# A change to a kernel

A Trainium2 kernel in raw Bass. Each change is traced through the code before it is run; then its result is given, and at the end why.

## The inputs

From the reference program:

~~~python
kernel_name = 'mk_adj_preln_d1_adj_r2_506873'
_drawn_inputs = setup_inputs
def setup_inputs(seed: int=0):
    np.random.seed(seed)
    _w = jnp.asarray
    def _rec_inputs():
        import jax
        import jax.numpy as jnp
        _gk = jax.random.key(seed)
        x = -0.000125 + 0.9999 * jax.random.normal(jax.random.fold_in(_gk, 1), (64, 128, 512), jnp.float32)
        _w = (1.0 + jnp.arange(128, dtype=jnp.float32)) ** (-0.5)
        _w = _w / _w.mean()
        _pij = jnp.clip(0.03125 * _w[:, None] * _w[None, :], 0.0, 1.0)
        _a = jax.random.uniform(jax.random.fold_in(_gk, 2), (128, 128)) < _pij
        adj = _a.astype(jnp.int32)
        return (x, adj)
    x, adj = _rec_inputs()
    def _L0_gnn_setup():
        import jax, jax.numpy as jnp
        import numpy as np
        B, N, E, H = (64, 256, 512, 16)
        DH = E // H
        key = jax.random.key(seed)
        ks = jax.random.split(key, 5)
        x = jax.random.normal(ks[0], (B, N, E), dtype=jnp.float32)
        Wqkv = jax.random.normal(ks[1], (E, 3 * E), dtype=jnp.float32) * 0.02
        bqkv = jnp.zeros((3 * E,), dtype=jnp.float32)
        Wproj = jax.random.normal(ks[2], (E, E), dtype=jnp.float32) * 0.02
        bproj = jnp.zeros((E,), dtype=jnp.float32)
        adj = jax.random.randint(ks[3], (N, N), 0, 2, dtype=jnp.int32)
        return {'x': x, 'Wqkv': Wqkv, 'bqkv': bqkv, 'Wproj': Wproj, 'bproj': bproj, 'adj': adj}
    _L0_gnn_all = _L0_gnn_setup()
    _L0_gnn_in = {k: v for k, v in _L0_gnn_all.items() if k in ('Wqkv', 'bqkv', 'Wproj', 'bproj')}
    del _L0_gnn_all
    return {'x': x, 'adj': adj, 'L0_gnn_Wqkv': _L0_gnn_in['Wqkv'], 'L0_gnn_bqkv': _L0_gnn_in['bqkv'], 'L0_gnn_Wproj': _L0_gnn_in['Wproj'], 'L0_gnn_bproj': _L0_gnn_in['bproj']}
def setup_inputs(seed=0):
    import zlib
    import numpy as np
    out = dict(_drawn_inputs(seed))
    spreads = {'L0_gnn_bqkv': (0.0, 0.1), 'L0_gnn_bproj': (0.0, 0.1)}
    factors = {}
    for name, (base, spread) in spreads.items():
        noise = np.random.default_rng([zlib.crc32(name.encode()), seed]).standard_normal(out[name].shape)
        drawn = base * np.exp(spread * noise) if base else spread * noise
        out[name] = jnp.asarray(drawn.astype(out[name].dtype))
    for name, factor in factors.items():
        out[name] = (out[name] * factor).astype(out[name].dtype)
    return out
~~~

## The kernel

This version passes the check below. Parts that the changes do not touch are left out, as marked.

~~~python
from contextlib import ExitStack
import concourse.bass as bass
from concourse import mybir
F32 = mybir.dt.float32
F32R = mybir.dt.float32r
I32 = mybir.dt.int32
ALU = mybir.AluOpType
ACT = mybir.ActivationFunctionType
AX_X = mybir.AxisListType.X
P = 128
HEADS = 16
EPS = 1e-5
MASKED = 2.0 ** 126
GROUP = 4
QUADRANT = 32
UNROLL = 2
def wait(engine, semaphore, value):
    if isinstance(value, int) and value <= 0:
        return
    engine.wait_ge(semaphore, value)
def graph_attention_block(nc, x, adj, w_qkv, b_qk_columns, b_v_columns, w_proj, b_proj, out):
    BATCHES, N, E = x.shape
    GROUPS = BATCHES // GROUP
    CHUNKS = E // P
    HPC = HEADS // CHUNKS
    DH = E // HEADS
    SCALE = float(DH) ** -0.5
    assert N == P and DH == QUADRANT and CHUNKS == GROUP and GROUPS % UNROLL == 0
    with ExitStack() as ctx:
        def sb(name, shape, dt=F32):
            return ctx.enter_context(nc.sbuf_tensor(name, shape, dt))
        def bank(name):
            return ctx.enter_context(nc.psum_tensor(name, [P, 512], F32))
        def sem(name):
            return ctx.enter_context(nc.semaphore(name))
# ... lines 36 to 39 left out
        bqk = sb("bqk", [P, 2 * CHUNKS])
# ... lines 41 to 45 left out
        x_in = sb("x_in", [P, 2, E])
# ... lines 47 to 52 left out
        q_pairs = sb("q_pairs", [P, 2, CHUNKS, 2, GROUP * N], F32R)
        kt = sb("kt", [P, 2, CHUNKS, GROUP * N])
        v = sb("v", [P, 2 * GROUP, E])
        kdiag_hi = sb("kdiag_hi", [P, CHUNKS, 2, 2, N], F32R)
        kdiag_lo = sb("kdiag_lo", [P, CHUNKS, 2, 2, N], F32R)
# ... lines 58 to 61 left out
        pt = sb("pt", [P, CHUNKS, HPC * N])
        yt_hi = sb("yt_hi", [P, CHUNKS, N], F32R)
        yt_lo = sb("yt_lo", [P, CHUNKS, N], F32R)
        residual = sb("residual", [P, 2, E])
        ps_scores = [bank("ps_scores0"), bank("ps_scores1")]
        ps_pt = [bank("ps_pt0"), bank("ps_pt1")]
        ps_qk = bank("ps_qk")
        ps_vo = bank("ps_vo")
        ps_ht = bank("ps_ht")
        ps_yt = bank("ps_yt")
        def q_bank(attention):
            return ps_qk if attention else ps_scores[0]
        def ht_bank(i, t):
            return (ps_ht, ps_yt, ps_vo, ps_pt[0])[t] if isinstance(i, int) and i == 0 else ps_ht
# ... lines 76 to 81 left out
        zeroed = sem("zeroed")
# ... lines 83 to 89 left out
        stats_ready = sem("stats_ready")
# ... lines 91 to 98 left out
        kt_ready = sem("kt_ready")
        q_in_psum = sem("q_in_psum")
        q_hi_ready = sem("q_hi_ready")
        q_ready = sem("q_ready")
        v_in_psum = sem("v_in_psum")
        v_ready = sem("v_ready")
        kdiag_hi_ready = sem("kdiag_hi_ready")
        kdiag_shifted_ready = sem("kdiag_shifted_ready")
        kdiag_ready = sem("kdiag_ready")
        scores_in_psum = sem("scores_in_psum")
        scores_masked = sem("scores_masked")
# ... lines 110 to 114 left out
        pt_ready = sem("pt_ready")
        pv_done = sem("pv_done")
        yt_hi_ready = sem("yt_hi_ready")
        yt_ready = sem("yt_ready")
        proj_in_psum = sem("proj_in_psum")
        res_biased = sem("res_biased")
        out_ready = sem("out_ready")
        def part(w, n):
            return w[:, :, n * E:(n + 1) * E]
# ... lines 124 to 129 left out
        W_K, W_Q, W_V, W_PROJ = range(4)
        pieces = [(W_K, slice(0, P)), (W_Q, slice(0, P)), (W_V, slice(0, E)),
                  (W_K, slice(P, E)), (W_Q, slice(P, E)), (W_PROJ, slice(0, E))]
        K_FIRST, Q_FIRST, V_ALL, K_REST, Q_REST, PROJ_ALL = range(6)
        adj_int = pt[:, 0, 0:P].bitcast(I32)
        def x_arrival(i, t):
            slot = t % 2
            if isinstance(i, int) and i == 0:
                return (x_in[:, slot, :], x_loaded[slot], 16) if t < 2 else (residual[:, slot, :], early_x_loaded[slot], 16)
            return x_in[:, slot, :], x_loaded[slot], 16 * (2 * i + t // 2)
        HALF = P // 2
        def half(jj):
            return slice(HALF * jj, HALF * (jj + 1))
        def spread(j, shifted):
            quadrant = (j + 2) % 4 if shifted else j
            return slice(QUADRANT * quadrant, QUADRANT * (quadrant + 1)), j // 2, j % 2
        def by_head(tile):
            return tile.rearrange("p (h n) -> p h n", h=HPC)
        def pipeline(engine, step, attention_step):
            first, last = 3, GROUPS - 1
            turns = (last - first + 1) // UNROLL
            for i in range(first):
                for t in range(GROUP):
                    step(i, t, i % 2, i < GROUPS, 1 <= i, 2 <= i, i == 2 and t == 0)
            with engine.Fori(first, first + turns * UNROLL, UNROLL) as base:
                for u in range(UNROLL):
                    for t in range(GROUP):
                        step(base + u, t, (first + u) % 2, True, True, True, False)
            for i in range(first + turns * UNROLL, GROUPS + 1):
                for t in range(GROUP):
                    step(i, t, i % 2, i < GROUPS, True, True, False)
            for t in range(GROUP):
                attention_step(GROUPS + 1, t, (GROUPS + 1) % 2)
        def has_next(i, t):
            return not isinstance(i, int) or 0 <= 4 * (i - 2) + t + 1 < BATCHES
        def group_steps(i, t):
            return 4 * (i - 1) if t < GROUP - 1 else 4 * i
        block = ctx.enter_context(nc.Block())
        @block.sync
        def _(sp):
            def load_x(i, t):
                f = 4 * i + t
                tile, loaded, _ = x_arrival(i, t)
                if not (isinstance(i, int) and i == 0):
                    sp.wait_ge(ht_in_psum, f - 1)
                sp.dma_start(tile, x[bass.ds(f, 1)].rearrange("b n e -> (b n) e")).then_inc(loaded, 16)
            def store(b, slot):
                sp.wait_ge(out_ready, b + 1)
                sp.dma_start(out[bass.ds(b, 1)].rearrange("b n e -> (b n) e"), residual[:, slot, :]).then_inc(stored[slot], 16)
            def load_weights(n):
                source = w_proj if n == W_PROJ else w_qkv[:, (E, 0, 2 * E)[n]:(2 * E, E, 3 * E)[n]]
                sp.dma_start(weights[n][0], source.rearrange("(k p) n -> p k n", p=P)).then_inc(w_loaded[n], 16)
# ... lines 182 to 185 left out
            sp.dma_start(adj_int, adj).then_inc(consts_loaded, 16)
            sp.dma_start(bqk[:, :], b_qk_columns).then_inc(consts_loaded, 16)
            sp.dma_start(bv[:, :], b_v_columns).then_inc(consts_loaded, 16)
            sp.dma_start(out_bias[:, :], b_proj.to_broadcast([P, E])).then_inc(consts_loaded, 16)
            load_weights(W_V)
            load_weights(W_PROJ)
            def step(i, t, par, front, middle, attention, opening):
                slot = t % 2
                if front and not (isinstance(i, int) and i == 0):
                    load_x(i, t)
                if attention:
                    a = 4 * (i - 2) + t
                    earlier = isinstance(i, int) and i == 2 and t < 2
                    if not earlier:
                        store(a - 2, slot)
                        sp.wait_ge(stored[slot], 16 * (2 * (i - 2) + t // 2))
                    sp.dma_start(residual[:, slot, :], x[bass.ds(a, 1)].rearrange("b n e -> (b n) e")).then_inc(res_loaded[slot], 16)
            pipeline(sp, step, lambda i, t, par: step(i, t, par, False, False, True, False))
            for b in (BATCHES - 2, BATCHES - 1):
                store(b, b % 2)
            for slot in range(2):
                sp.wait_ge(stored[slot], 16 * (BATCHES // 2))
        @block.gpsimd
        def _(pool):
            nc.gpsimd.memset(identity[:, :], 0.0).then_inc(zeroed, 1)
            nc.gpsimd.memset(minus_half[:, :], -0.5).then_inc(zeroed, 1)
            pool.wait_ge(zeroed, 2)
            nc.gpsimd.affine_select(out=identity[:, :], in_=identity[:, :], compare_op=ALU.not_equal, fill=1.0, base=0,
                                    pattern=[[-1, P]], channel_multiplier=1).then_inc(identity_ready, 1)
            nc.gpsimd.memset(kdiag_hi[:, :, :, :, :].bitcast(F32), 0.0).then_inc(zeroed, 1)
            nc.gpsimd.memset(kdiag_lo[:, :, :, :, :].bitcast(F32), 0.0).then_inc(zeroed, 1)
            def inverse_std(f, slot):
                pool.wait_ge(eps_added, f + 1)
                nc.gpsimd.tensor_tensor(rstd[:, slot, :], var_eps[:, slot, :], minus_half[:, :], ALU.pow).then_inc(rstd_ready, 1)
            def bias_residual(i, t):
                slot = t % 2
                pool.wait_ge(res_loaded[slot], 16 * (2 * (i - 2) + t // 2 + 1))
                pool.wait_ge(out_bias_ready, 1)
                nc.gpsimd.tensor_tensor(residual[:, slot, :], residual[:, slot, :], out_bias[:, :],
                                        ALU.add).then_inc(res_biased, 1)
            def normalise_probs(a, c):
                pool.wait_ge(inv_sum_ready, 4 * a + c + 1)
                heads = slice(HPC * c, HPC * (c + 1))
                nc.gpsimd.tensor_tensor(by_head(probs[:, c, :]), by_head(probs[:, c, :]),
                                        inv_sum[:, heads].unsqueeze(2).to_broadcast([P, HPC, N]),
                                        ALU.mult).then_inc(probs_ready, 1)
            def step(i, t, par, front, middle, attention, opening):
                a = 4 * (i - 2) + t
                if attention:
                    if not opening:
                        bias_residual(i, t)
                    normalise_probs(a, 0)
                if front:
                    inverse_std(4 * i + t, t % 2)
                if attention:
                    normalise_probs(a, 1)
                    normalise_probs(a, 2)
                    normalise_probs(a, 3)
                    if opening:
                        bias_residual(i, t)
            def attention_step(i, t, par):
                a = 4 * (i - 2) + t
                for c in range(CHUNKS):
                    normalise_probs(a, c)
                bias_residual(i, t)
            pipeline(pool, step, attention_step)
        @block.scalar
        def _(act):
            def split_high(piece):
                n, columns = pieces[piece]
                act.wait_ge(w_loaded[n], 16)
                stage, high, _ = weights[n]
                nc.scalar.activation(high[:, :, columns], stage[:, :, columns], ACT.Copy).then_inc(w_hi_ready, 1)
            def exp_chunk(a, c):
                act.wait_ge(neg_max_ready, 4 * a + c + 1)
                for h in range(HPC * c, HPC * (c + 1)):
                    tile = probs[:, c, N * (h % HPC):N * (h % HPC + 1)]
                    last = nc.scalar.activation(tile, tile, ACT.Exp, bias=neg_max[:, h:h + 1], scale=-1.0, accum_out=row_sum[:, h:h + 1])
                last.then_inc(exp_ready, 1)
            def keep_v(m, i, t, par):
                act.wait_ge(v_in_psum, m + 1)
                wait(act, pv_done, 16 * (i - 2))
                nc.scalar.activation(v[:, GROUP * (1 - par) + t, :], ps_vo[:, :], ACT.Copy).then_inc(v_ready, 1)
            def pt_chunk(a, c):
                act.wait_ge(pt_in_psum, 4 * a + c + 1)
                wait(act, pv_done, 4 * a)
                nc.scalar.activation(pt[:, c, :], ps_pt[c % 2][:, :], ACT.Copy).then_inc(pt_ready, 1)
            def spread_shifted(a, i, t, par, quadrants, first):
                npar, nt = (par if t < 3 else 1 - par, (t + 1) % GROUP)
                if first:
                    wait(act, scores_in_psum, 4 * (a + 1))
                    act.wait_ge(zeroed, 4)
                    act.wait_ge(kt_ready, group_steps(i, t))
                for j in quadrants:
                    rows, jj, block = spread(j, True)
                    nc.scalar.activation(kdiag_hi[rows, :, jj, block, :],
                                         kt[QUADRANT * j:QUADRANT * (j + 1), npar, :, N * nt:N * (nt + 1)],
                                         ACT.Copy).then_inc(kdiag_shifted_ready, 1)
            def yt_high(a):
                act.wait_ge(pv_done, 4 * (a + 1))
                wait(act, proj_in_psum, a)
                nc.scalar.activation(yt_hi[:, :, :], ps_yt[:, :].rearrange("p (c n) -> p c n", c=CHUNKS),
                                     ACT.Copy).then_inc(yt_hi_ready, 1)
            def step(i, t, par, front, middle, attention, opening):
                f, m, a = 4 * i + t, 4 * (i - 1) + t, 4 * (i - 2) + t
                if attention:
                    exp_chunk(a, 0)
                if middle:
                    if isinstance(i, int) and i == 1 and t == 0:
                        act.wait_ge(consts_loaded, 64)
                    act.wait_ge(k_in_psum, m + 1)
                    wait(act, kdiag_ready, 16 * (i - 2))
                    nc.scalar.activation(kt[:, 1 - par, t, :], ps_qk[:, :], ACT.Identity,
                                         bias=bqk[:, CHUNKS + t:CHUNKS + t + 1]).then_inc(kt_ready, 1)
                if attention:
                    exp_chunk(a, 1)
                    exp_chunk(a, 2)
                    exp_chunk(a, 3)
                    pt_chunk(a, 0)
                if has_next(i, t):
                    spread_shifted(a, i, t, par, (0, 1), True)
                if attention:
                    pt_chunk(a, 1)
                if has_next(i, t):
                    spread_shifted(a, i, t, par, (2, 3), False)
                if middle:
                    act.wait_ge(q_in_psum, m + 1)
                    wait(act, scores_in_psum, 16 * (i - 2))
                    for jj in range(2):
                        nc.scalar.activation(q_pairs[half(jj), 1 - par, t, jj, :], q_bank(attention)[half(jj), :], ACT.Identity,
                                             bias=bqk[half(jj), t:t + 1]).then_inc(q_hi_ready, 1)
                if attention:
                    pt_chunk(a, 2)
                    pt_chunk(a, 3)
                if front:
                    act.wait_ge(ht_in_psum, f + 1)
                    wait(act, v_in_psum, 4 * (i - 1))
                    nc.scalar.activation(ht_hi[:, par, :, N * t:N * (t + 1)], ht_bank(i, t)[:, :].rearrange("p (k n) -> p k n", k=CHUNKS),
                                         ACT.Relu).then_inc(ht_hi_ready, 1)
                if attention:
                    yt_high(a)
                if middle:
                    keep_v(m, i, t, par)
                if isinstance(i, int):
                    for piece in {(0, 1): (K_FIRST,), (0, 2): (Q_FIRST,), (0, 3): (V_ALL, K_REST, Q_REST),
                                  (1, 0): (PROJ_ALL,)}.get((i, t), ()):
                        split_high(piece)
            def attention_step(i, t, par):
                a = 4 * (i - 2) + t
                exp_chunk(a, 0)
                if t > 0:
                    yt_high(a - 1)
                exp_chunk(a, 1)
                exp_chunk(a, 2)
                exp_chunk(a, 3)
                if has_next(i, t):
                    spread_shifted(a, i, t, par, (0, 1), True)
                pt_chunk(a, 0)
                if has_next(i, t):
                    spread_shifted(a, i, t, par, (2, 3), False)
                pt_chunk(a, 1)
                pt_chunk(a, 2)
                pt_chunk(a, 3)
            pipeline(act, step, attention_step)
            yt_high(BATCHES - 1)
        @block.vector
        def _(dve):
            def row_stats(i, t):
                tile, loaded, count = x_arrival(i, t)
                dve.wait_ge(loaded, count)
                nc.vector.bn_stats(stats[:, :], tile).then_inc(stats_ready, 1)
            def moments(f, slot):
                nc.vector.bn_aggr(mean_var[:, slot, :], stats[:, :]).then_inc(moments_ready, 1)
                dve.wait_ge(moments_ready, f + 1)
                nc.vector.tensor_scalar(var_eps[:, slot, :], mean_var[:, slot, 1:2], EPS, None, ALU.add).then_inc(eps_added, 1)
            def normalise(i, t):
                f, slot = 4 * i + t, t % 2
                dve.wait_ge(rstd_ready, f + 1)
                rows = x_arrival(i, t)[0]
                nc.vector.tensor_scalar(rows, rows, mean_var[:, slot, 0:1], rstd[:, slot, :],
                                        ALU.subtract, ALU.mult).then_inc(normed_ready, 1)
            def split_low(piece):
                n, columns = pieces[piece]
                dve.wait_ge(w_hi_ready, piece + 1)
                stage, high, low = weights[n]
                nc.vector.tensor_tensor(low[:, :, columns], stage[:, :, columns], high[:, :, columns].bitcast(F32),
                                        ALU.subtract).then_inc(w_ready, 1)
            def low_ht(i, t, par):
                f = 4 * i + t
                dve.wait_ge(ht_hi_ready, f + 1)
                nc.vector.scalar_tensor_tensor(out=ht_lo[:, par, :, N * t:N * (t + 1)],
                                               in0=ht_bank(i, t)[:, :].rearrange("p (k n) -> p k n", k=CHUNKS), scalar=0.0,
                                               in1=ht_hi[:, par, :, N * t:N * (t + 1)].bitcast(F32),
                                               op0=ALU.max, op1=ALU.subtract).then_inc(ht_ready, 1)
            def widen_bv():
                dve.wait_ge(consts_loaded, 64)
                wide = bv[:, :].unsqueeze(2).to_broadcast([P, CHUNKS, P])
                nc.vector.tensor_copy(yt_hi[:, :, :], wide).then_inc(bv_wide_ready, 1)
                dve.wait_ge(bv_wide_ready, 1)
                nc.vector.tensor_tensor(yt_lo[:, :, :], wide, yt_hi[:, :, :].bitcast(F32), ALU.subtract).then_inc(bv_wide_ready, 1)
            def make_out_bias():
                dve.wait_ge(bv_projected, 1)
                nc.vector.tensor_tensor(out_bias[:, :], ps_yt[:, :], out_bias[:, :], ALU.add).then_inc(out_bias_ready, 1)
            def make_mask():
                dve.wait_ge(consts_loaded, 64)
                dve.wait_ge(identity_ready, 1)
                nc.vector.tensor_tensor(mask_bias[:, :], adj_int, identity[:, :], ALU.add).then_inc(mask_step, 1)
                dve.wait_ge(mask_step, 1)
                nc.vector.tensor_scalar(mask_bias[:, :], mask_bias[:, :], 0.0, None, ALU.is_gt).then_inc(mask_step, 1)
                dve.wait_ge(mask_step, 2)
                nc.vector.tensor_scalar(mask_bias[:, :], mask_bias[:, :], 1.0, -MASKED, ALU.subtract, ALU.mult).then_inc(mask_step, 1)
                dve.wait_ge(mask_step, 3)
            def masked_max(a, c):
                dve.wait_ge(scores_in_psum, 4 * a + c + 1)
                wait(dve, pt_in_psum, 4 * a + c - 3)
                nc.vector.scalar_tensor_tensor(out=by_head(probs[:, c, :]), in0=by_head(ps_scores[c % 2][:, :]), scalar=-SCALE,
                                               in1=mask_bias[:, :].unsqueeze(1).to_broadcast([P, HPC, N]),
                                               op0=ALU.mult, op1=ALU.add).then_inc(scores_masked, 1)
                heads = slice(HPC * c, HPC * (c + 1))
                dve.wait_ge(scores_masked, 4 * a + c + 1)
                nc.vector.tensor_reduce(neg_max[:, heads], by_head(probs[:, c, :]), AX_X, ALU.min).then_inc(neg_max_ready, 1)
            def invert_sum(a, c):
                heads = slice(HPC * c, HPC * (c + 1))
                dve.wait_ge(exp_ready, 4 * a + c + 1)
                nc.vector.reciprocal(inv_sum[:, heads], row_sum[:, heads]).then_inc(inv_sum_ready, 1)
            def add_residual(b, slot):
                dve.wait_ge(proj_in_psum, b + 1)
                dve.wait_ge(res_biased, b + 1)
                nc.vector.tensor_tensor(residual[:, slot, :], ps_vo[:, :], residual[:, slot, :], ALU.add).then_inc(out_ready, 1)
            def spread_high(a, i, t, par):
                npar, nt = (par if t < 3 else 1 - par, (t + 1) % GROUP)
                dve.wait_ge(kt_ready, group_steps(i, t))
                wait(dve, scores_in_psum, 4 * (a + 1))
                dve.wait_ge(zeroed, 4)
                for j in range(HPC):
                    rows, jj, block = spread(j, False)
                    nc.vector.tensor_copy(kdiag_hi[rows, :, jj, block, :],
                                          kt[rows, npar, :, N * nt:N * (nt + 1)]).then_inc(kdiag_hi_ready, 1)
            def spread_low(a, t, par):
                npar, nt = (par if t < 3 else 1 - par, (t + 1) % GROUP)
                for j in range(HPC):
                    rows, jj, block = spread(j, False)
                    dve.wait_ge(kdiag_hi_ready, 4 * (a + 1) + j + 1)
                    nc.vector.tensor_tensor(kdiag_lo[rows, :, jj, block, :], kt[rows, npar, :, N * nt:N * (nt + 1)],
                                            kdiag_hi[rows, :, jj, block, :].bitcast(F32),
                                            ALU.subtract).then_inc(kdiag_ready, 1)
            def yt_low(a):
                dve.wait_ge(yt_hi_ready, a + 1)
                nc.vector.tensor_tensor(yt_lo[:, :, :], ps_yt[:, :].rearrange("p (c n) -> p c n", c=CHUNKS),
                                        yt_hi[:, :, :].bitcast(F32), ALU.subtract).then_inc(yt_ready, 1)
            def first_front():
                def rows(t):
                    row_stats(0, t)
                    dve.wait_ge(stats_ready, t + 1)
                    moments(t, t % 2)
                rows(0)
                rows(1)
                normalise(0, 0)
                rows(2)
                normalise(0, 1)
                rows(3)
                normalise(0, 2)
                low_ht(0, 0, 0)
                normalise(0, 3)
                low_ht(0, 1, 0)
                split_low(K_FIRST)
                low_ht(0, 2, 0)
                split_low(Q_FIRST)
                low_ht(0, 3, 0)
                split_low(V_ALL)
                split_low(K_REST)
                split_low(Q_REST)
            def step(i, t, par, front, middle, attention, opening):
                f, m, a = 4 * i + t, 4 * (i - 1) + t, 4 * (i - 2) + t
                if not middle:
                    if t == 0:
                        first_front()
                    return
                if attention:
                    masked_max(a, 0)
                if front:
                    row_stats(i, t)
                if attention:
                    masked_max(a, 1)
                if front:
                    dve.wait_ge(stats_ready, f + 1)
                if attention:
                    invert_sum(a, 0)
                if front:
                    moments(f, t % 2)
                if attention:
                    masked_max(a, 2)
                    invert_sum(a, 1)
                    masked_max(a, 3)
                    invert_sum(a, 2)
                if has_next(i, t):
                    spread_high(a, i, t, par)
                if attention and not opening:
                    add_residual(a - 1, (t - 1) % 2)
                if attention:
                    invert_sum(a, 3)
                if has_next(i, t):
                    spread_low(a, t, par)
                if opening:
                    make_out_bias()
                if front:
                    normalise(i, t)
                for jj in range(2):
                    dve.wait_ge(q_hi_ready, 2 * m + jj + 1)
                    done = nc.vector.scalar_tensor_tensor(out=q_pairs[half(1 - jj), 1 - par, t, jj, :],
                                                          in0=q_bank(attention)[half(jj), :], scalar=bqk[half(jj), t:t + 1],
                                                          in1=q_pairs[half(jj), 1 - par, t, jj, :].bitcast(F32),
                                                          op0=ALU.add, op1=ALU.subtract)
                done.then_inc(q_ready, 1)
                if front:
                    low_ht(i, t, par)
                if isinstance(i, int) and (i, t) == (1, 0):
                    split_low(PROJ_ALL)
                if isinstance(i, int) and (i, t) == (1, 1):
                    widen_bv()
                    make_mask()
                if attention:
                    yt_low(a)
            def attention_step(i, t, par):
                a = 4 * (i - 2) + t
                masked_max(a, 0)
                masked_max(a, 1)
                invert_sum(a, 0)
                masked_max(a, 2)
                if t > 0:
                    yt_low(a - 1)
                invert_sum(a, 1)
                masked_max(a, 3)
                invert_sum(a, 2)
                if has_next(i, t):
                    spread_high(a, i, t, par)
                invert_sum(a, 3)
                if has_next(i, t):
                    spread_low(a, t, par)
                add_residual(a - 1, (t - 1) % 2)
# ... lines 526 to 529 left out
        def _(pe):
            pe.wait_ge(identity_ready, 1)
            def three_passes(out_tile, stationary, moving, ks, first, last):
                (s_hi, s_lo), (m_hi, m_lo) = stationary, moving
                for k in ks:
                    for n, (s, m) in enumerate(((s_hi, m_hi), (s_hi, m_lo), (s_lo, m_hi))):
                        done = nc.tensor.matmul(out_tile, s(k), m(k), start=(first and k == ks[0] and n == 0),
                                                stop=(last and k == ks[-1] and n == 2))
                return done
            def projection(out_tile, stationary, moving, half):
                ks = list(range(CHUNKS // 2)) if half == 0 else list(range(CHUNKS // 2, CHUNKS))
                return three_passes(out_tile, stationary, moving, ks, half == 0, half == 1)
            def parts(hi, lo, at):
                return (lambda k: at(hi, k)), (lambda k: at(lo, k))
            def qk_half(bank, i, t, par, offset, half):
                return projection(bank[:, :],
                                  parts(wqkv_hi, wqkv_lo, lambda w, k: w[:, k, offset + P * t:offset + P * (t + 1)]),
                                  parts(ht_hi, ht_lo, lambda h, k: h[:, 1 - par, k, :]), half)
            def k_half(i, t, par, half, attention, opening):
                m = 4 * (i - 1) + t
                if half == 0:
                    if isinstance(i, int) and i == 1 and t < 2:
                        pe.wait_ge(w_ready, (K_FIRST, K_REST)[t] + 1)
                    if t == 0:
                        pe.wait_ge(ht_ready, 4 * i)
                    if attention and not opening:
                        pe.wait_ge(q_ready, m)
                    else:
                        wait(pe, kt_ready, m)
                done = qk_half(ps_qk, i, t, par, E, half)
                if half == 1:
                    done.then_inc(k_in_psum, 1)
            def q_half(i, t, par, half, attention):
                m = 4 * (i - 1) + t
                if half == 0:
                    if isinstance(i, int) and i == 1 and t < 2:
                        pe.wait_ge(w_ready, (Q_FIRST, Q_REST)[t] + 1)
                    if attention:
                        pe.wait_ge(kt_ready, m + 1)
                    else:
                        wait(pe, q_ready, m)
                done = qk_half(q_bank(attention), i, t, par, 0, half)
                if half == 1:
                    done.then_inc(q_in_psum, 1)
            def v_half(i, t, par, half, after_projection):
                if isinstance(i, int) and i == 1 and t == 0 and half == 0:
                    pe.wait_ge(w_ready, V_ALL + 1)
                if half == 0 and after_projection:
                    pe.wait_ge(out_ready, 4 * (i - 2) + t)
                elif half == 0:
                    wait(pe, v_ready, 4 * (i - 1) + t)
                done = projection(ps_vo[:, :],
                                  parts(ht_hi, ht_lo, lambda h, k: h[:, 1 - par, k, N * t:N * (t + 1)]),
                                  parts(wqkv_hi, wqkv_lo, lambda w, k: w[:, k, 2 * E:3 * E]), half)
                if half == 1:
                    done.then_inc(v_in_psum, 1)
            def proj_half(b, vs, half):
                if half == 0:
                    pe.wait_ge(yt_ready, b + 1)
                    pe.wait_ge(v_ready, vs)
                done = projection(ps_vo[:, :], parts(yt_hi, yt_lo, lambda y, k: y[:, k, :]),
                                  parts(wproj_hi, wproj_lo, lambda w, k: w[:, k, :]), half)
                if half == 1:
                    done.then_inc(proj_in_psum, 1)
            def scores(i, t, par, c):
                a = 4 * (i - 2) + t
                if c == 0:
                    pe.wait_ge(kdiag_ready, 4 * (a + 1))
                    pe.wait_ge(kdiag_shifted_ready, 4 * (a + 1))
                    if t == 0:
                        pe.wait_ge(q_ready, 4 * (i - 1))
                wait(pe, scores_masked, 4 * a + c - 1)
                for jj in range(2):
                    q_tile = q_pairs[:, par, c, jj, N * t:N * (t + 1)]
                    pair = ps_scores[c % 2][:, 2 * N * jj:2 * N * (jj + 1)]
                    nc.tensor.matmul(pair, q_tile, kdiag_hi[:, c, jj, :, :], start=True, stop=False)
                    last = nc.tensor.matmul(pair, q_tile, kdiag_lo[:, c, jj, :, :], start=False, stop=True)
                last.then_inc(scores_in_psum, 1)
            def transpose_probs(a, c):
                pe.wait_ge(probs_ready, 4 * a + c + 1)
                wait(pe, pt_ready, 4 * a + c - 1)
                for j in range(HPC):
                    last = nc.tensor.transpose(ps_pt[c % 2][:, N * j:N * (j + 1)], probs[:, c, N * j:N * (j + 1)], identity[:, :])
                last.then_inc(pt_in_psum, 1)
            def pv(i, t, par, c):
                a = 4 * (i - 2) + t
                if c == 0:
                    if isinstance(a, int) and a == 0:
                        pe.wait_ge(out_bias_ready, 1)
                    pe.wait_ge(v_ready, a + 1)
                    wait(pe, yt_ready, a)
                pe.wait_ge(pt_ready, 4 * a + c + 1)
                for j in range(HPC):
                    h = HPC * c + j
                    last = nc.tensor.matmul(ps_yt[QUADRANT * j:QUADRANT * (j + 1), N * c:N * (c + 1)],
                                            v[:, GROUP * par + t, DH * h:DH * (h + 1)],
                                            pt[:, c, N * j:N * (j + 1)], start=True, stop=True)
                last.then_inc(pv_done, 1)
            def transpose_rows(i, t):
                f = 4 * i + t
                pe.wait_ge(normed_ready, f + 1)
                if not (isinstance(i, int) and i == 0):
                    pe.wait_ge(ht_ready, f)
                for k in range(CHUNKS):
                    last = nc.tensor.transpose(ht_bank(i, t)[:, N * k:N * (k + 1)], x_arrival(i, t)[0][:, P * k:P * (k + 1)], identity[:, :])
                last.then_inc(ht_in_psum, 1)
            def project_bv():
                pe.wait_ge(w_ready, PROJ_ALL + 1)
                pe.wait_ge(bv_wide_ready, 2)
                last = three_passes(ps_yt[:, :], parts(yt_hi, yt_lo, lambda y, k: y[:, k, :]),
                                    parts(wproj_hi, wproj_lo, lambda w, k: w[:, k, :]), list(range(CHUNKS)), True, True)
                last.then_inc(bv_projected, 1)
            def step(i, t, par, front, middle, attention, opening):
                a, v_steps = 4 * (i - 2) + t, 4 * (i - 1) + t
                if not attention:
                    if middle:
                        k_half(i, t, par, 0, attention, opening)
                        k_half(i, t, par, 1, attention, opening)
                        q_half(i, t, par, 0, attention)
                        q_half(i, t, par, 1, attention)
                        v_half(i, t, par, 0, False)
                        v_half(i, t, par, 1, False)
                    transpose_rows(i, t)
                    return
                scores(i, t, par, 0)
                k_half(i, t, par, 0, attention, opening)
                scores(i, t, par, 1)
                k_half(i, t, par, 1, attention, opening)
                scores(i, t, par, 2)
                if not opening:
                    proj_half(a - 1, v_steps, 0)
                scores(i, t, par, 3)
                if not opening:
                    proj_half(a - 1, v_steps, 1)
                else:
                    project_bv()
                q_half(i, t, par, 0, attention)
                transpose_probs(a, 0)
                q_half(i, t, par, 1, attention)
                transpose_probs(a, 1)
                v_half(i, t, par, 0, not opening)
                transpose_probs(a, 2)
                transpose_probs(a, 3)
                v_half(i, t, par, 1, not opening)
                if front:
                    transpose_rows(i, t)
                pv(i, t, par, 0)
                pv(i, t, par, 1)
                pv(i, t, par, 2)
                pv(i, t, par, 3)
            def attention_step(i, t, par):
                a = 4 * (i - 2) + t
                scores(i, t, par, 0)
                if t > 0:
                    pv(i, t - 1, par, 1)
                    transpose_probs(a - 1, 3)
                scores(i, t, par, 1)
                if t > 0:
                    pv(i, t - 1, par, 2)
                    pv(i, t - 1, par, 3)
                scores(i, t, par, 2)
                scores(i, t, par, 3)
                transpose_probs(a, 0)
                proj_half(a - 1, BATCHES, 0)
                transpose_probs(a, 1)
                proj_half(a - 1, BATCHES, 1)
                transpose_probs(a, 2)
                pv(i, t, par, 0)
                if t == GROUP - 1:
                    pv(i, t, par, 1)
                    transpose_probs(a, 3)
                    pv(i, t, par, 2)
                    pv(i, t, par, 3)
            pipeline(pe, step, attention_step)
            proj_half(BATCHES - 1, BATCHES, 0)
            proj_half(BATCHES - 1, BATCHES, 1)
def kernel(x, adj, L0_gnn_Wqkv, L0_gnn_bqkv, L0_gnn_Wproj, L0_gnn_bproj):
    import numpy as np
    import concourse.bacc as bacc
    from concourse.bass_utils import run_bass_kernel_spmd
    e = L0_gnn_Wproj.shape[0]
    bqkv = np.asarray(L0_gnn_bqkv)
    arrays = {
        "x": np.ascontiguousarray(x),
        "adj": np.ascontiguousarray(adj),
        "w_qkv": np.ascontiguousarray(L0_gnn_Wqkv),
        "b_qk_columns": np.ascontiguousarray(bqkv[:2 * e].reshape(2 * e // P, P).T),
        "b_v_columns": np.ascontiguousarray(bqkv[2 * e:].reshape(e // P, P).T),
# ... lines 718 to 721 left out
    args = [nc.dram_tensor(f"in_{name}", a.shape, mybir.dt.from_np(a.dtype), kind="ExternalInput").ap()
            for name, a in arrays.items()]
    out = nc.dram_tensor("out_0", arrays["x"].shape, F32, kind="ExternalOutput").ap()
# ... lines 725 to 728 left out
~~~

## The check

Each version is built for the chip and then run in the instruction-level simulator with its race detector on. The run must end, and the outputs must be finite and agree with the reference within bounds. A version can fail by a data race, a semaphore race, a deadlock, NaN or inf, wrong values, a read of memory that it has not written, or a refusal by the build. The simulator fills memory that was never written with NaN and refuses most reads of bytes that still belong to an earlier tile.

## Change 1, to the kernel above

~~~diff
--- before.py
+++ after.py
@@ -161,7 +161,11 @@
             for t in range(GROUP):
                 attention_step(GROUPS + 1, t, (GROUPS + 1) % 2)
         def has_next(i, t):
-            return not isinstance(i, int) or 0 <= 4 * (i - 2) + t + 1 < BATCHES
+            return not isinstance(i, int) or 0 <= 4 * (i - 2) + t + 1 < BATCHES - GROUP
+        def is_last_middle(i):
+            return isinstance(i, int) and i == GROUPS
+        def q_whole(c):
+            return x_in[:, c, :] if c < 2 else kt[:, GROUPS % 2, c, :]
         def group_steps(i, t):
             return 4 * (i - 1) if t < GROUP - 1 else 4 * i
         block = ctx.enter_context(nc.Block())
@@ -311,7 +315,13 @@
                 if middle:
                     act.wait_ge(q_in_psum, m + 1)
                     wait(act, scores_in_psum, 16 * (i - 2))
-                    for jj in range(2):
+                    if is_last_middle(i):
+                        if t == 2:
+                            act.wait_ge(kdiag_ready, 4 * (BATCHES - GROUP))
+                            act.wait_ge(kdiag_shifted_ready, 4 * (BATCHES - GROUP))
+                        nc.scalar.activation(q_whole(t), q_bank(attention)[:, :], ACT.Identity,
+                                             bias=bqk[:, t:t + 1]).then_inc(q_hi_ready, 2)
+                    for jj in range(2 if not is_last_middle(i) else 0):
                         nc.scalar.activation(q_pairs[half(jj), 1 - par, t, jj, :], q_bank(attention)[half(jj), :], ACT.Identity,
                                              bias=bqk[half(jj), t:t + 1]).then_inc(q_hi_ready, 1)
                 if attention:
@@ -337,12 +347,8 @@
                     yt_high(a - 1)
                 exp_chunk(a, 1)
                 exp_chunk(a, 2)
+                pt_chunk(a, 0)
                 exp_chunk(a, 3)
-                if has_next(i, t):
-                    spread_shifted(a, i, t, par, (0, 1), True)
-                pt_chunk(a, 0)
-                if has_next(i, t):
-                    spread_shifted(a, i, t, par, (2, 3), False)
                 pt_chunk(a, 1)
                 pt_chunk(a, 2)
                 pt_chunk(a, 3)
@@ -490,13 +496,129 @@
                     make_out_bias()
                 if front:
                     normalise(i, t)
-                for jj in range(2):
+                for jj in range(2 if not is_last_middle(i) else 0):
                     dve.wait_ge(q_hi_ready, 2 * m + jj + 1)
                     done = nc.vector.scalar_tensor_tensor(out=q_pairs[half(1 - jj), 1 - par, t, jj, :],
                                                           in0=q_bank(attention)[half(jj), :], scalar=bqk[half(jj), t:t + 1],
                                                           in1=q_pairs[half(jj), 1 - par, t, jj, :].bitcast(F32),
                                                           op0=ALU.add, op1=ALU.subtract)
-                done.then_inc(q_ready, 1)
+                if not is_last_middle(i):
+                    done.then_inc(q_ready, 1)
+                if front:
+                    low_ht(i, t, par)
+                if isinstance(i, int) and (i, t) == (1, 0):
+                    split_low(PROJ_ALL)
+                if isinstance(i, int) and (i, t) == (1, 1):
+                    widen_bv()
+                    make_mask()
+                if attention:
+                    yt_low(a)
+            def attention_step(i, t, par):
+                a = 4 * (i - 2) + t
+                if t == 0:
+                    masked_max(a, 0)
+                masked_max(a, 1)
+                invert_sum(a, 0)
+                masked_max(a, 2)
+                if t > 0:
+                    yt_low(a - 1)
+                invert_sum(a, 1)
+                masked_max(a, 3)
+                invert_sum(a, 2)
+                add_residual(a - 1, (t - 1) % 2)
+                if t < GROUP - 1:
+                    masked_max(a + 1, 0)
+                invert_sum(a, 3)
+            def add_residual(b, slot):
+                dve.wait_ge(proj_in_psum, b + 1)
+                dve.wait_ge(res_biased, b + 1)
+                nc.vector.tensor_tensor(residual[:, slot, :], ps_vo[:, :], residual[:, slot, :], ALU.add).then_inc(out_ready, 1)
+            def spread_high(a, i, t, par):
+                npar, nt = (par if t < 3 else 1 - par, (t + 1) % GROUP)
+                dve.wait_ge(kt_ready, group_steps(i, t))
+                wait(dve, scores_in_psum, 4 * (a + 1))
+                dve.wait_ge(zeroed, 4)
+                for j in range(HPC):
+                    rows, jj, block = spread(j, False)
+                    nc.vector.tensor_copy(kdiag_hi[rows, :, jj, block, :],
+                                          kt[rows, npar, :, N * nt:N * (nt + 1)]).then_inc(kdiag_hi_ready, 1)
+            def spread_low(a, t, par):
+                npar, nt = (par if t < 3 else 1 - par, (t + 1) % GROUP)
+                for j in range(HPC):
+                    rows, jj, block = spread(j, False)
+                    dve.wait_ge(kdiag_hi_ready, 4 * (a + 1) + j + 1)
+                    nc.vector.tensor_tensor(kdiag_lo[rows, :, jj, block, :], kt[rows, npar, :, N * nt:N * (nt + 1)],
+                                            kdiag_hi[rows, :, jj, block, :].bitcast(F32),
+                                            ALU.subtract).then_inc(kdiag_ready, 1)
+            def yt_low(a):
+                dve.wait_ge(yt_hi_ready, a + 1)
+                nc.vector.tensor_tensor(yt_lo[:, :, :], ps_yt[:, :].rearrange("p (c n) -> p c n", c=CHUNKS),
+                                        yt_hi[:, :, :].bitcast(F32), ALU.subtract).then_inc(yt_ready, 1)
+            def first_front():
+                def rows(t):
+                    row_stats(0, t)
+                    dve.wait_ge(stats_ready, t + 1)
+                    moments(t, t % 2)
+                rows(0)
+                rows(1)
+                normalise(0, 0)
+                rows(2)
+                normalise(0, 1)
+                rows(3)
+                normalise(0, 2)
+                low_ht(0, 0, 0)
+                normalise(0, 3)
+                low_ht(0, 1, 0)
+                split_low(K_FIRST)
+                low_ht(0, 2, 0)
+                split_low(Q_FIRST)
+                low_ht(0, 3, 0)
+                split_low(V_ALL)
+                split_low(K_REST)
+                split_low(Q_REST)
+            def step(i, t, par, front, middle, attention, opening):
+                f, m, a = 4 * i + t, 4 * (i - 1) + t, 4 * (i - 2) + t
+                if not middle:
+                    if t == 0:
+                        first_front()
+                    return
+                if attention:
+                    masked_max(a, 0)
+                if front:
+                    row_stats(i, t)
+                if attention:
+                    masked_max(a, 1)
+                if front:
+                    dve.wait_ge(stats_ready, f + 1)
+                if attention:
+                    invert_sum(a, 0)
+                if front:
+                    moments(f, t % 2)
+                if attention:
+                    masked_max(a, 2)
+                    invert_sum(a, 1)
+                    masked_max(a, 3)
+                    invert_sum(a, 2)
+                if has_next(i, t):
+                    spread_high(a, i, t, par)
+                if attention and not opening:
+                    add_residual(a - 1, (t - 1) % 2)
+                if attention:
+                    invert_sum(a, 3)
+                if has_next(i, t):
+                    spread_low(a, t, par)
+                if opening:
+                    make_out_bias()
+                if front:
+                    normalise(i, t)
+                for jj in range(2 if not is_last_middle(i) else 0):
+                    dve.wait_ge(q_hi_ready, 2 * m + jj + 1)
+                    done = nc.vector.scalar_tensor_tensor(out=q_pairs[half(1 - jj), 1 - par, t, jj, :],
+                                                          in0=q_bank(attention)[half(jj), :], scalar=bqk[half(jj), t:t + 1],
+                                                          in1=q_pairs[half(jj), 1 - par, t, jj, :].bitcast(F32),
+                                                          op0=ALU.add, op1=ALU.subtract)
+                if not is_last_middle(i):
+                    done.then_inc(q_ready, 1)
                 if front:
                     low_ht(i, t, par)
                 if isinstance(i, int) and (i, t) == (1, 0):
@@ -552,7 +674,9 @@
                         pe.wait_ge(w_ready, (K_FIRST, K_REST)[t] + 1)
                     if t == 0:
                         pe.wait_ge(ht_ready, 4 * i)
-                    if attention and not opening:
+                    if is_last_middle(i) and t > 0:
+                        pe.wait_ge(q_hi_ready, 2 * m)
+                    elif attention and not opening:
                         pe.wait_ge(q_ready, m)
                     else:
                         wait(pe, kt_ready, m)
@@ -604,6 +728,15 @@
                     pair = ps_scores[c % 2][:, 2 * N * jj:2 * N * (jj + 1)]
                     nc.tensor.matmul(pair, q_tile, kdiag_hi[:, c, jj, :, :], start=True, stop=False)
                     last = nc.tensor.matmul(pair, q_tile, kdiag_lo[:, c, jj, :, :], start=False, stop=True)
+                last.then_inc(scores_in_psum, 1)
+            def whole_scores(i, t, par, c):
+                a = 4 * (i - 2) + t
+                pe.wait_ge(q_hi_ready, 2 * BATCHES)
+                pe.wait_ge(scores_masked, 4 * a + c - 1)
+                for j in range(HPC):
+                    rows = slice(QUADRANT * j, QUADRANT * (j + 1))
+                    last = nc.tensor.matmul(ps_scores[c % 2][:, N * j:N * (j + 1)], q_whole(c)[rows, N * t:N * (t + 1)],
+                                            kt[rows, par, c, N * t:N * (t + 1)], start=True, stop=True)
                 last.then_inc(scores_in_psum, 1)
             def transpose_probs(a, c):
                 pe.wait_ge(probs_ready, 4 * a + c + 1)
@@ -679,27 +812,22 @@
                 pv(i, t, par, 3)
             def attention_step(i, t, par):
                 a = 4 * (i - 2) + t
-                scores(i, t, par, 0)
-                if t > 0:
-                    pv(i, t - 1, par, 1)
-                    transpose_probs(a - 1, 3)
-                scores(i, t, par, 1)
-                if t > 0:
-                    pv(i, t - 1, par, 2)
-                    pv(i, t - 1, par, 3)
-                scores(i, t, par, 2)
-                scores(i, t, par, 3)
+                if t == 0:
+                    whole_scores(i, t, par, 0)
+                    whole_scores(i, t, par, 1)
+                whole_scores(i, t, par, 2)
+                whole_scores(i, t, par, 3)
+                proj_half(a - 1, BATCHES, 0)
                 transpose_probs(a, 0)
-                proj_half(a - 1, BATCHES, 0)
+                proj_half(a - 1, BATCHES, 1)
                 transpose_probs(a, 1)
-                proj_half(a - 1, BATCHES, 1)
+                if t < GROUP - 1:
+                    whole_scores(i, t + 1, par, 0)
+                    whole_scores(i, t + 1, par, 1)
                 transpose_probs(a, 2)
-                pv(i, t, par, 0)
-                if t == GROUP - 1:
-                    pv(i, t, par, 1)
-                    transpose_probs(a, 3)
-                    pv(i, t, par, 2)
-                    pv(i, t, par, 3)
+                transpose_probs(a, 3)
+                for c in range(CHUNKS):
+                    pv(i, t, par, c)
             pipeline(pe, step, attention_step)
             proj_half(BATCHES - 1, BATCHES, 0)
             proj_half(BATCHES - 1, BATCHES, 1)
~~~

### Trace

1. The hunks in order:
   - `has_next` gets the bound `BATCHES - GROUP`; `is_last_middle` and `q_whole` are added.
   - ACT step: at i = 16 the whole Q goes to `x_in` or `kt`, and `q_hi_ready` rises by 2.
   - ACT attention step: spreads are removed and `pt_chunk(a, 0)` precedes `exp_chunk(a, 3)`.
   - DVE: the Q loop is guarded, a new `attention_step` is inserted, and the helpers and `step` are repeated.
   - PE `k_half`: a `q_hi_ready` wait is added.
   - PE `whole_scores`: plain fp32 matmuls of 32 rows into `ps_scores`.
   - PE `attention_step`: reordered.

2. Trips: GROUPS = 16 and BATCHES = 64. `pipeline` unrolls i = 0..2, loops i = 3..14, unrolls 15 and 16, and then attends i = 17. In the loop i is not an int, so `is_last_middle` is false and `has_next` is true. At i = 16, a+1 = 57, 58, 59, 60, so spreads run for t = 0..2 and stop at t = 3. At i = 1, t = 3, a+1 = 0 still opens the spreads. The total is 60 spreads, giving `kdiag_ready` and `kdiag_shifted_ready` 240 each. The new ACT waits ask for 4*60 = 240.

3. Which DVE `attention_step` is bound? The hunk ends inside the repeated `step`, and the old `attention_step` still follows unchanged. Python binds the last definition, so the old order runs: masks 0 and 1, invert 0, mask 2, `yt_low(a-1)`, invert 1, mask 3, inverts 2 and 3, `add_residual`. The inserted order is dead code. The deadlock question must use the old order.

4. Is `x_in` free for Q chunks 0 and 1? The last readers are the PE transposes of f = 62 and 63. At i = 15, t = 3, ACT executed `act.wait_ge(ht_in_psum, f + 1)` with 64. Those transposes followed `normed_ready`, hence the DMA and `row_stats`. At i = 16 `front` is false, so `sp` loads nothing more there. The Q writes are ordered.

5. Is `kt[:, 0, 2:4, :]` free for Q chunks 2 and 3? Group 14's K lives there and i = 16 spreads read it with `npar = 0`. At t = 2 ACT waits for 240 on both semaphores, covering the last DVE and ACT reads (a+1 = 59). Chunk 3 follows on the same queue.
   Can that wait hang? DVE `spread_low(58)` follows `add_residual(57)`, which needs `proj_half(57)`, issued on PE before this step's `q_half`. `invert_sum(58, 3)` needs an exp that ACT issued earlier. ACT issued its own shifted spreads earlier too. It can be met.
   New K of group 15 goes to parity 1, and at i = 17 `par` is 1, so `kt[rows, par, c]` names group 15 and `q_whole` names the other half.

6. Bank `ps_qk`: `q_bank(True)` is `ps_qk`. `q_half` waits `kt_ready` m+1 before overwriting K. At i = 16, t = 0, `k_half` waits `q_ready` 60, exactly DVE's total through i = 15. At t = 1 it waits `q_hi_ready` 2*61 = 122: 120 from i ≤ 15 plus 2. DVE no longer reads this bank there, so ACT's completion suffices. ACT's Q activation reads PSUM and writes F32 SBUF, with a legal bias column.
   Total `q_hi_ready` is 128 = `2 * BATCHES`, from one engine. The Trainium skill lists compute increments as 1; an increment of 2 is a small build risk, and nothing printed refuses it. No DVE wait needs an intermediate odd value at i = 16, since the loop has zero trips. `done` is guarded too.

7. Bank reuse in `whole_scores`: `ps_scores[c % 2]` was last used two chunks earlier. (60,0) waits 239, meaning (59,2) masked. (60,3) waits 242. (61,0) waits 243, and (61,1) waits 244. Each covers the previous tenant.

8. PE at t = 0: scores (60,0..3), projection 59 half 0, transpose 0, half 1, transpose 1, scores (61,0) and (61,1), transposes 2 and 3, pv 0..3. Scores (61,1) needs (60,3) masked. DVE reaches it after `invert_sum(60, 1)`, needing `exp_chunk(60, 1)`, which ACT runs before any `pt_chunk`. ACT `pt_chunk(60, 0)` needs transpose (60,0), whose probabilities need only invert 0. Then exp 3 runs. Transpose 2 needs `pt_ready` 241 and transpose 3 needs 242, and both arrive.

9. PE at t = 1: scores (61,2) needs 245, the mask of (61,0). The old DVE order issues that after `add_residual(59)`, whose projection PE has already done. Projection 60 needs `yt_ready` 61. DVE runs `yt_low(60)` after mask (61,2), available because scores (61,2) precede the projection. ACT runs `yt_high(60)` after exp (61,0) with `pv_done` 244. DVE mask (61,3) needs `pt_in_psum` 244, reached at t = 0. Then scores (62,0) and (62,1) need 247 and 248, both attainable. t = 2 repeats this. At t = 3 the look-ahead is skipped. The final projection needs `yt_low(63)`; that tail is in lines left out.

10. Pool and sync: normalisation of a = 61 follows `bias_residual` of 60, whose load follows `store(58)` and `out_ready` 59, reached at i = 16, t = 3. For a = 62, `store(60)` needs `out_ready` 61 from DVE at t = 1, which needs nothing from the later Pool work. No cycle closes.

11. Other buffers in the tail: mask (61,0) overwrites `probs` after `pt_in_psum` 241. `pt_chunk(61, c)` waits `pv_done` 244, and all of pv(60) has been issued. Projection 60 overwrites `ps_vo` after `yt_low(60)`, behind `add_residual(59)` on DVE. pv(61) waits `yt_ready` 61 before touching `ps_yt`.

12. Operands of `whole_scores`: both F32, both from the same 32-partition start 0, 32, 64 or 96, with 128 columns each. Four outputs of 128 columns fill 512 columns, one bank. Each is a single start/stop product in disjoint columns, so clearing the bits loses nothing. The sum over 32 rows is head j's q·k, and `masked_max` applies SCALE as before.

13. Do the four matmuls conflict? They sit in four different row tiles and write one bank with no wait between. The Trainium skill's PSUM page says different row tiles may not write one bank × quadrant at once, and reports error 1004 on silicon. That is a real hardware hazard. Its tensor page also says matmuls start and complete in program order, so written values are ordered on the one queue. Whether the simulator flags overlap inside PE's own queue cannot be settled from the code.

14. Weighing: waits, counts and parities close, and the stale DVE order still progresses. The riskiest SBUF access is Q into `kt` half 0, closed by the `kdiag_ready` and `kdiag_shifted_ready` waits of 240. The one open fault is the row-tile bank sharing, which would appear as a PSUM conflict if checked. The increment of 2 ranks below it. The forecast is a pass, with B as the main alternative.

Verdict before the run: it passes the check (chance of passing: 68 in 100).

### Result

The version failed with a data race.

~~~text
PsumBankConflict: PSUM bank conflict (core 0): PE WRITE(ps_scores0) and the earlier PE WRITE(ps_scores0) both use PSUM bank 0, partitions 0-31, and nothing orders them: the earlier instruction is PE instruction #6161 and engine PE is only synchronized with PE instructions through #6138. PSUM collision: two Tensor Engine matmuls from different row tiles (stationary operands at SBUF partitions 0 and 32, tiling mode 32x128) write the same PSUM bank quadrant (partitions 0-127 and 0-127) without ordering. The PE array runs different row tiles of one tiling mode concurrently; on trn2 this is NRT error 1004 (PSUM_COLLISION) at 4 or more fp32 columns per matmul and silently wrong sums at 1-2 columns.
Prior Instruction I-6815 :  PE Matmult wait:S[scores_masked]>=239 out=[dt.float32@ps_scores0_set:[[512, 128], [1, 128]]] in=[dt.float32@kt_set+2048:[[4096, 32], [1, 128]], dt.float32@x_in_set:[[1024, 32], [1, 128]]] start_tensor_calc=True stop_tensor_calc=True tile_size=(32, 128) tile_position=(0, 0) 
Current Instruction I-6816 :  PE Matmult out=[dt.float32@ps_scores0_set+128:[[512, 128], [1, 128]]] in=[dt.float32@kt_set+133120:[[4096, 32], [1, 128]], dt.float32@x_in_set+32768:[[1024, 32], [1, 128]]] start_tensor_calc=True stop_tensor_calc=True tile_size=(32, 128) tile_position=(32, 0) 
~~~

## Trying a fix

Step 13 found it. PE writes I-6815 and I-6816 are heads 0 and 1 of `whole_scores`, with stationary rows at partitions 0 and 32, both in `ps_scores0`; PE is synchronized only through #6138, before #6161. Each next row tile needs its predecessor's completion; a semaphore keeps the bank layout `masked_max` reads.

~~~diff
--- before.py
+++ after.py
@@ -120,4 +120,5 @@
         res_biased = sem("res_biased")
         out_ready = sem("out_ready")
+        row_tile_done = sem("row_tile_done")
         def part(w, n):
             return w[:, :, n * E:(n + 1) * E]
@@ -738,4 +739,7 @@
                     last = nc.tensor.matmul(ps_scores[c % 2][:, N * j:N * (j + 1)], q_whole(c)[rows, N * t:N * (t + 1)],
                                             kt[rows, par, c, N * t:N * (t + 1)], start=True, stop=True)
+                    if j < HPC - 1:
+                        last.then_inc(row_tile_done, 1)
+                        pe.wait_ge(row_tile_done, (HPC - 1) * (CHUNKS * t + c) + j + 1)
                 last.then_inc(scores_in_psum, 1)
             def transpose_probs(a, c):
~~~

Each row tile now starts after the previous one has completed. The calls run in ascending t and c, three increments each, so the waits climb 1 to 48 without a gap; only PE produces them, one at a time, so no cycle or semaphore race arises. The fourth matmul still raises `scores_in_psum`, and `scores_masked` orders the bank's reuse. The remaining risk is a fault behind this one in the reordered tail, whose waits close on a recount. Chance of passing: 87 in 100.

The patched version passed the check.

The pass confirms that a completion wait between successive row tiles clears the conflict in all sixteen `whole_scores` calls, and that the `q_hi_ready` increment of 2 and the reordered tail hold in this check. The patched version was not run on a chip. The new waits order the row tiles within one call; the next call writes the other bank, and the reuse of a bank two calls later is ordered by `scores_masked`. On DVE the tail that ran is the old `attention_step`, since the later definition still replaces the inserted one. The recount of the tail does not cover the DVE lines left out after that function, on which the last projection's wait for `yt_ready` rests. The patch cures the fault and gives up only the overlap of the four row tiles in a call; the whole Q, the plain fp32 scores and the look-ahead stay.

## Why change 1 failed

The deciding rule is in the Trainium skill's page on PSUM: different row tiles must not write one bank × quadrant at the same time. Neither queue order nor disjoint columns prevents that. The page measured error 1004 at 4 or more fp32 columns, and each matmul here writes 128, so the same error is to be expected on a chip. This kernel on a chip: not run.

Before the change, `scores` gave every matmul a `q_tile` of all 128 partitions and let the zeros of `kdiag_hi` and `kdiag_lo` separate the heads, so no two row tiles met.

The trace in hindsight. Step 13 found the pair and the rule, then let "matmuls start and complete in program order" soften it and called the checker's view unsettled. That sentence orders starts and completions; it does not keep row tiles from running concurrently. Lines `q_whole(c)[rows, N * t:N * (t + 1)]` and `ps_scores[c % 2]` were enough to forecast the PSUM conflict. Step 14 then ranked it below a pass.

The increment of 2 that steps 6 and 14 held as a build risk stands in the patched version too, so it did not stop that version in the check.

Step 10 is off by one: `store(60)` gates the residual load and bias of 62, and so the Pool normalisation of 63. Normalisation of 62 waits behind `store(59)` with `out_ready` 60, reached at i = 17, t = 0. Its conclusion of no cycle still holds. The recounted semaphore values of steps 7 to 9 agree.

To carry over. When a change splits a full-height matmul into matmuls of fewer rows, list each one's operand start partition and PSUM bank. Two different row tiles of one tiling mode that write one bank × quadrant must be ordered by the completion of the first, through a wait on PE itself, an explicit drain of PE or another engine's semaphore, even on the TensorE queue and with disjoint columns. Otherwise each needs a bank × quadrant of its own.
